# A change to a kernel

A Trainium2 kernel in raw Bass. Each change is traced through the code before it is run; then its result is given, and at the end why.

## The inputs

From the reference program:

~~~python
kernel_name = 'mk_early_fusion_d1_tok_img1024_r4_8daf4b'
~~~

The reference program's inputs, by name, type and shape:

~~~text
x: float32 [32, 3, 96, 96]
txt: float32 [32, 32, 256]
L0_tok_ln1_g: float32 [768]
L0_tok_ln1_b: float32 [768]
L0_tok_W_proj: float32 [768, 256]
L0_tok_b_proj: float32 [256]
L0_tok_ln2_g: float32 [256]
L0_tok_ln2_b: float32 [256]
L0_tok_cls_token: float32 [1, 1, 256]
L0_tok_pos_emb: float32 [1, 37, 256]
L0_attn_q_w: float32 [16, 64, 256]
L0_attn_q_b: float32 [16, 1, 64]
L0_attn_k_w: float32 [16, 64, 256]
L0_attn_k_b: float32 [16, 1, 64]
L0_attn_v_w: float32 [16, 64, 256]
L0_attn_v_b: float32 [16, 1, 64]
L0_attn_l_w: float32 [256, 1024]
L0_attn_l_b: float32 [1, 256]
L0_ffn_w_g: float32 [256, 8]
L0_ffn_c_fc: float32 [8, 256, 1024]
L0_ffn_c_proj: float32 [8, 1024, 256]
~~~

## The kernel

This version passes the check below. Parts that the changes do not touch are left out, as marked.

~~~python
from contextlib import ExitStack
import concourse.bass as bass
from concourse import mybir
F32 = mybir.dt.float32
F32R = mybir.dt.float32r
BF16 = mybir.dt.bfloat16
I32 = mybir.dt.int32
U32 = mybir.dt.uint32
ALU = mybir.AluOpType
ACT = mybir.ActivationFunctionType
AX = mybir.AxisListType.X
BATCH, SEQ, D = 32, 69, 256
NPATCH, NTXT, PD = 36, 32, 768
HEADS, HD = 16, 64
NEXP, FF, TOPK = 8, 1024, 2
TOKENS = BATCH * SEQ
CAP = TOPK * 5 * TOKENS // (4 * NEXP)
CAP += CAP % 2
EPS = 1e-5
SCALE = HD ** -0.5
KD = D // 128
KP = PD // 128
KF = FF // 128
PAIRS = HEADS // 2
PT = BATCH * NPATCH // 128
PIECES = range(2, 8)
PIECE = 3 * HEADS * HD // len(PIECES)
BPG = 4
GROUPS = BATCH // BPG
GT = BPG * SEQ
TPG = 3
TR = GT // TPG
TILES = GROUPS * TPG
NQKV = 3 * PAIRS
START = [*range(8), *range(16, 20), *range(8, 16), *range(20, NQKV)]
UNITS = 2 * BPG
UH = HEADS // 2
UP = UH // 2
ROW = D + 1 + NEXP
NSLOT = NEXP * CAP
XR = CAP // 6
XT = CAP // XR
HALVES = ((0, CAP // 2 + CAP // 2 % 2), (CAP // 2 + CAP // 2 % 2, CAP))
CHOICES = TOPK * NEXP
PICKS = 11
PLACED = 5
FOUND = 4
FAR = 1 << 20
def runs(first, count):
    found = []
    for b in range(BPG):
        n = 0
        while n < count:
            t, r = divmod(b * SEQ + first + n, TR)
            m = min(count - n, TR - r)
            found.append((b, n, r, t, m))
            n += m
    return found
POS_RUNS = runs(0, 1 + NPATCH)
PATCH_RUNS = runs(1, NPATCH)
TEXT_RUNS = runs(1 + NPATCH, NTXT)
class Step:
    def __init__(self, i, k=None, span=1):
        self.i, self.k, self.span = i, k, span
    def of(self, f):
        if self.k is None:
            return f(self.i)
        return self.k * (f(self.i + self.span) - f(self.i)) + f(self.i)
def sweep(eng, body, n, head, tail, span):
    for i in range(head):
        body(Step(i))
    with eng.Fori(0, (n - head - tail) // span) as k:
        for i in range(head, head + span):
            body(Step(i, k, span))
    for i in range(n - tail, n):
        body(Step(i))
def wait(eng, sem, step, f):
    assert step.k is None or f(step.i) >= 0
    if step.k is not None or f(step.i) > 0:
        eng.wait_ge(sem, step.of(f))
def wait_apart(eng, sem, step, f):
    wait(eng, sem, step, f)
    if step.k is not None:
        eng.nop(nofuse=True)
def bank_uses():
    order = [("xt", 0, c) for c in range(KD)] + [("qkv", 0, c) for c in START]
    for g in range(GROUPS + 1):
        for u in range(UNITS):
            order += group_uses(g, u)
    return {use: (n % 2, n // 2 + 1) for n, use in enumerate(order)}
def qkv_of(u):
    first = (0, 0, 5, 8, 12, 15, 19, 22, NQKV)
    return range(first[u], first[u + 1])
# ... lines 94 to 106 left out
def program(nc, patches, txt, ln1_g, ln1_b, w_proj, b_proj, ln2_g, ln2_b, cls, pos,
            w_qkv, b_qkv, w_l, b_l, w_g, c_fc, c_proj, ident_in, out):
    USE = bank_uses()
    z_dram = nc.dram_tensor("patch_rows", (PT * 128, D), F32, kind="Internal").ap()
    slots_dram = nc.dram_tensor("slot_rows", (TOPK * NSLOT, ROW), F32, kind="Internal").ap()
    ctx = ExitStack()
    with ctx:
        def sb(name, shape, dt=F32, stack=ctx):
            return stack.enter_context(nc.sbuf_tensor(name, shape, dt))
        def sem(name):
            return ctx.enter_context(nc.semaphore(name))
        pair = [ctx.enter_context(nc.psum_tensor(f"pair{i}", [128, 2, 512], F32)) for i in range(2)]
        shared = [ctx.enter_context(nc.psum_tensor(f"shared{i}", [128, 512], F32)) for i in range(2)]
        vt_ps = ctx.enter_context(nc.psum_tensor("vt_ps", [128, 512], F32))
        ct_ps = ctx.enter_context(nc.psum_tensor("ct_ps", [128, 512], F32))
        ident = sb("ident", [128, 128])
        rows = sb("rows", [TR, TILES, D])
        ids = sb("ids", [TR, TILES, 1], I32)
        xg1 = sb("xg1", [XR, XT, ROW])
        pos_sb = sb("pos_sb", [TR, TPG, D])
        tri = sb("tri", [TR, TR], BF16)
        ones = sb("ones", [TR, XR], BF16)
        half = sb("half", [128, TPG])
        minus1 = sb("minus1", [TR, TPG])
        expert = sb("expert", [TR, TPG, NEXP])
        limit = sb("limit", [XR, TPG, TOPK, NEXP])
        place_of = sb("place_of", [XR, NEXP, XT])
        sent = sb("sent", [TR, TPG, ROW])
        logits = sb("logits", [TR, TPG, NEXP])
        is_top = sb("is_top", [TR, TPG, NEXP])
# ... lines 137 to 141 left out
        e_gap = sb("e_gap", [TR, TPG])
        denom = sb("denom", [TR, TPG])
        prob = sb("prob", [TR, TOPK, TPG])
# ... lines 145 to 173 left out
        zb_sb = sb("zb_sb", [128, D], F32, bmem)
        with ExitStack() as amem:
            pT_hi = [sb(f"pT_hi{i}", [128, KP, 128], F32R, amem) for i in range(2)]
            pT_lo = [sb(f"pT_lo{i}", [128, KP, 128], F32R, amem) for i in range(2)]
            a_stat = sb("a_stat", [128, 2, 6], F32, amem)
            a_mv = sb("a_mv", [128, 2], F32, amem)
            a_rs = sb("a_rs", [128, 1], F32, amem)
            wp_g = sb("wp_g", [128, KP, D], F32, amem)
            g1_sb = sb("g1_sb", [128, KP], F32, amem)
            b1_sb = sb("b1_sb", [128, KP], F32, amem)
        flat0 = qkv[0][:, :, :].rearrange("p c n -> p (c n)")
        flat1 = qkv[1][:, :, :].rearrange("p c n -> p (c n)")
        wq_raw = flat1[:, 0:KD * NQKV * 128].rearrange("p (k n) -> p k n", k=KD)
        wl_raw = flat0[:, 0:PAIRS * D].rearrange("p (k n) -> p k n", k=PAIRS)
        at = PAIRS * D
        wp_raw = flat0[:, at:at + KP * D].rearrange("p (k n) -> p k n", k=KP)
        at += KP * D
        patch = [flat0[:, at + i * PD:at + (i + 1) * PD] for i in range(2)]
        at += 2 * PD
        b1_wide = flat0[:, at:at + KP * 128].rearrange("p (k n) -> p k n", k=KP)
        wp_hi = ctx_hi[:, :, :].rearrange("p c n -> p (c n)")[:, 0:KP * D].rearrange("p (k n) -> p k n", k=KP)
        wp_lo = ctx_lo[:, :, :].rearrange("p c n -> p (c n)")[:, 0:KP * D].rearrange("p (k n) -> p k n", k=KP)
# ... lines 196 to 226 left out
            xg = [sb("xg0", [XR, XT, ROW], F32, cmem), xg1]
            yrow = [sb(f"yrow{i}", [XR, XT, D], F32, cmem) for i in range(2)]
        s_const, s_wp, s_small, s_wll = (sem(n) for n in ("s_const", "s_wp", "s_small", "s_wll"))
        s_wql = [sem(f"s_wql{i}") for i in range(2)]
        s_patch = [sem(f"s_patch{i}") for i in range(2)]
        s_pos, s_ident, s_wq_lo2 = (sem(n) for n in ("s_pos", "s_ident", "s_wq_lo2"))
        s_a_rs, s_z_rs, s_n_rs, s_m_rs, s_half = (sem(n) for n in ("s_a_rs", "s_z_rs", "s_n_rs", "s_m_rs", "s_half"))
        s_rest_rows = sem("s_rest_rows")
        s_zdma = [sem(f"s_zdma{i}") for i in range(2)]
        s_rows = [sem(f"s_rows{i}") for i in range(2)]
        s_a_ln, s_pn, s_pT, s_pT_hi, s_pT_lo, s_z, s_z1, s_zn, s_zrow, s_wp_s, s_wp_hi, s_wp_lo, s_b1w, s_bw, s_zb = (
            sem(n) for n in ("s_a_ln", "s_pn", "s_pT", "s_pT_hi", "s_pT_lo", "s_z", "s_z1", "s_zn", "s_zrow",
                             "s_wp_s", "s_wp_hi", "s_wp_lo", "s_b1w", "s_bw", "s_zb"))
        s_z_ln, s_zmul = sem("s_z_ln"), sem("s_zmul")
        s_wq_hi, s_wq_lo, s_wl_hi, s_wl_lo = (sem(n) for n in ("s_wq_hi", "s_wq_lo", "s_wl_hi", "s_wl_lo"))
        s_full = [sem(f"s_full{i}") for i in range(2)]
        s_free = [sem(f"s_free{i}") for i in range(2)]
        s_h, s_n_ln, s_xn, s_xT_hi, s_xT_lo, s_qkv = (sem(n) for n in ("s_h", "s_n_ln", "s_xn", "s_xT_hi", "s_xT_lo", "s_qkv"))
        s_vt, s_score, s_top, s_sub, s_exp, s_zs, s_zi, s_val, s_ctx, s_c_hi, s_c_lo = (
# ... lines 246 to 248 left out
        s_masks, s_pick, s_place, s_found, s_found_ix, s_chosen, s_rank, s_gap, s_egap, s_prob, s_x2c, s_fill, s_sent = (
            sem(n) for n in ("s_masks", "s_pick", "s_place", "s_found", "s_found_ix", "s_chosen", "s_rank", "s_gap", "s_egap",
                             "s_prob", "s_x2c", "s_fill", "s_sent"))
# ... lines 252 to 257 left out
        def use(kind, step, shift, c):
            bank = USE[(kind, step.i + shift, c)][0]
            return bank, lambda i: USE[(kind, i + shift, c)][1]
        def f32(ap):
            return ap.bitcast(F32)
        def piece(st):
            c = st.of(lambda i: (i - 2) * PIECE)
            return slice(c, c + PIECE) if st.k is None else bass.ds(c, PIECE)
        block = ctx.enter_context(nc.Block())
        @block.sync
        def _(sp):
            sp.dma_start(patch[0], patches[0]).then_inc(s_patch[0], 16)
            sp.dma_start(wp_raw, w_proj.rearrange("(k p) n -> p k n", p=128)).then_inc(s_wp, 16)
            sp.dma_start(ident[:, :], ident_in).then_inc(s_ident, 16)
            sp.dma_start(g1_sb[:, :], ln1_g).then_inc(s_small, 16)
            sp.dma_start(b1_sb[:, :], ln1_b).then_inc(s_small, 16)
            sp.dma_start(g2_sb[:, :], ln2_g.broadcast_to([128, D])).then_inc(s_small, 16)
            sp.dma_start(b2_sb[:, :], ln2_b.broadcast_to([128, D])).then_inc(s_small, 16)
            sp.dma_start(zb_sb[:, :], b_proj.broadcast_to([128, D])).then_inc(s_small, 16)
            sp.dma_start(patch[1], patches[1]).then_inc(s_patch[1], 16)
            sp.dma_start(bq_sb[:, :], b_qkv).then_inc(s_const, 16)
            sp.dma_start(bl_sb[:, :], b_l).then_inc(s_const, 16)
# ... lines 280 to 282 left out
            for b in range(BPG):
                t, r = divmod(b * SEQ, TR)
                sp.dma_start(every[r:r + 1, t, :, :], cls.unsqueeze(1).broadcast_to([1, GROUPS, D])).then_inc(s_rest_rows, 16)
            for b, n, r, t, m in TEXT_RUNS:
                sp.dma_start(every[r:r + m, t, :, :], txt_seq[b, n:n + m, :, :]).then_inc(s_rest_rows, 16)
# ... lines 288 to 291 left out
            def load_rows(st, shift):
                g = st.of(lambda i: i + shift)
                for n in range(2):
                    wait_apart(sp, s_zdma[(st.i + shift + n) % 2], st, lambda i: 16 * ((i + shift + n) // 2 + 1))
                if st.i + shift >= 2:
                    wait_apart(sp, s_rows[(st.i + shift) % 2], st, lambda i: 16 * len(PATCH_RUNS) * ((i + shift) // 2))
                for b, n, r, t, m in PATCH_RUNS:
                    sp.dma_start(rows[r:r + m, bass.ds(g * TPG + t, 1), 0:D],
                                 z_dram[bass.ds((g * BPG + b) * NPATCH + n, m), :].rearrange("(m o) d -> m o d", o=1))\
                      .then_inc(s_rows[(st.i + shift) % 2], 16)
            def stage_a(st):
                if st.i in PIECES:
                    w = piece(st)
                    sp.dma_start(wq_raw[:, :, w], w_qkv.rearrange("(k p) n -> p k n", p=128)[:, :, w])\
                      .then_inc(s_wql[st.i % 2], 16)
                if st.i + 2 < PT:
                    wait_apart(sp, s_pT, st, lambda i: i + 1)
                    j = st.of(lambda i: i + 2)
                    sp.dma_start(patch[st.i % 2], patches[bass.ds(j, 1), :, :].rearrange("o p n -> (o p) n"))\
                      .then_inc(s_patch[st.i % 2], 16)
                if PT - 2 <= st.i <= PT:
                    load_rows(Step(st.i), 2 - PT)
                if st.i >= 2:
                    j = st.of(lambda i: i - 2)
                    wait_apart(sp, s_zrow, st, lambda i: i - 1)
                    sp.dma_start(z_dram[bass.ds(j * 128, 128), :], z_row[st.i % 2][:, :]).then_inc(s_zdma[st.i % 2], 16)
# ... lines 318 to 332 left out
            def load_fc(e):
                sp.dma_start(raw_fc[:, :, :], c_fc[e].rearrange("o (k p) n -> p (o k) n", p=128)).then_inc(s_fcl, 16)
            def load_pj(e):
                sp.dma_start(raw_pj[:, :, :], c_proj[e].rearrange("o (k p) n -> p (o k) n", p=128)).then_inc(s_pjl, 16)
# ... lines 337 to 342 left out
            def stage_d(st):
                if st.i + 1 < NEXP:
                    nxt = st.of(lambda i: i + 1)
                    wait_apart(sp, s_fc_lo, st, lambda i: 4 * (i + 1))
                    load_fc(bass.ds(nxt, 1))
                    wait_apart(sp, s_pj_lo, st, lambda i: 4 * (i + 1))
                    load_pj(bass.ds(nxt, 1))
# ... lines 350 to 353 left out
        def _(pool):
            pool.memset(half[:, :], -0.5).then_inc(s_half, 1)
            pool.memset(pos_sb[:, :, :], 0.0).then_inc(s_pool, 1)
            pool.memset(xg[1][:, :, :], 0.0).then_inc(s_pool, 1)
            pool.wait_ge(s_pool, 2)
            pool.memset(xg[1][:, :, D:D + 1].bitcast(I32), FAR).then_inc(s_pool, 1)
            pool.memset(ones[:, :], 1.0).then_inc(s_masks, 1)
            pool.memset(tri[:, :], 1.0).then_inc(s_masks, 1)
            pool.memset(minus1[:, :], -1.0).then_inc(s_masks, 1)
            pool.wait_ge(s_masks, 3)
            pool.affine_select(out=tri[:, :], in_=tri[:, :], compare_op=ALU.is_gt, fill=0.0, base=0,
                               pattern=[[1, TR]], channel_multiplier=-1).then_inc(s_masks, 1)
            pool.iota(carry[:, :], pattern=[[NSLOT, TOPK], [CAP, NEXP]], base=0, channel_multiplier=0,
                      allow_small_or_imprecise_dtypes=True).then_inc(s_masks, 1)
            pool.iota(expert[:, :, :], pattern=[[0, TPG], [1, NEXP]], base=0, channel_multiplier=0,
                      allow_small_or_imprecise_dtypes=True).then_inc(s_masks, 1)
            pool.iota(limit[:, :, :, :], pattern=[[0, TPG], [NSLOT, TOPK], [CAP, NEXP]], base=CAP, channel_multiplier=0,
                      allow_small_or_imprecise_dtypes=True).then_inc(s_masks, 1)
            pool.iota(place_of[:, :, :], pattern=[[CAP, NEXP], [XR, XT]], base=0, channel_multiplier=1,
                      allow_small_or_imprecise_dtypes=True).then_inc(s_masks, 1)
            pool.iota(ids[:, :, :], pattern=[[TR, TILES], [0, 1]], base=0, channel_multiplier=1).then_inc(s_masks, 1)
            def root(rs, st, ready, f, done):
                wait(pool, ready, st, f)
                pool.tensor_tensor(rs, rs, half[0:rs.shape[0], 0:rs.shape[1]], ALU.pow).then_inc(done, 1)
            def add_positions(st, shift):
                g = st.of(lambda i: i + shift)
                wait(pool, s_rows[(st.i + shift) % 2], st, lambda i: 16 * len(PATCH_RUNS) * ((i + shift) // 2 + 1))
                r = rows[:, g * TPG:(g + 1) * TPG, 0:D] if st.k is None else rows[:, bass.ds(g * TPG, TPG), 0:D]
                pool.tensor_tensor(r, r, pos_sb[:, :, :], ALU.add).then_inc(s_h, 1)
            def root_in(st, shift):
                root(n_rs[:, :], st, s_n_ln, lambda i: 3 * (i + shift + 1), s_n_rs)
            def stage_a(st):
                if st.i == PT - 1:
                    pool.wait_ge(s_pos, 16 * len(POS_RUNS))
                    pool.wait_ge(s_rest_rows, 16 * (BPG + len(TEXT_RUNS)))
                    add_positions(Step(0), 0)
                if st.i == PT:
                    root_in(Step(0), 0)
                if st.i + 1 < PT:
                    root(a_rs[:, :], st, s_a_ln, lambda i: 3 * (i + 2), s_a_rs)
                if st.i >= 2:
                    p = st.i % 2
                    wait(pool, s_zn, st, lambda i: i - 1)
                    pool.tensor_tensor(z_row[p][:, :], z_row[p][:, :], g2_sb[:, :], ALU.mult).then_inc(s_zmul, 1)
                    wait(pool, s_zmul, st, lambda i: i - 1)
                    pool.tensor_tensor(z_row[p][:, :], z_row[p][:, :], b2_sb[:, :], ALU.add).then_inc(s_zrow, 1)
                if 1 <= st.i <= PT:
                    root(z_rs[:, :], st, s_z_ln, lambda i: 3 * i, s_z_rs)
                if st.i in PIECES:
                    w = piece(st)
                    wait(pool, s_wq_hi, st, lambda i: i - 1)
                    pool.tensor_tensor(wq_lo[:, 0, w], wq_raw[:, 0, w], f32(wq_hi[:, 0, w]), ALU.subtract)\
                        .then_inc(s_wq_lo, 1)
            pool.wait_ge(s_half, 1)
            root(a_rs[:, :], Step(0), s_a_ln, lambda i: 3, s_a_rs)
            pool.wait_ge(s_small, 80)
            sweep(pool, stage_a, PT + 2, 3, 4, 2)
            def root_mid(st, shift):
                if st.i + shift >= 1:
                    wait_apart(pool, s_sent, st, lambda i: 16 * TOPK * TPG * (i + shift))
                root(m_rs[:, :], st, s_m_ln, lambda i: 3 * (i + shift + 1), s_m_rs)
                g = st.of(lambda i: i + shift)
                t = slice(g * TPG, (g + 1) * TPG) if st.k is None else bass.ds(g * TPG, TPG)
                pool.tensor_copy(sent[:, :, D:D + 1].bitcast(I32), ids[:, t, :]).then_inc(s_x2c, 1)
            def weigh(st, shift):
                def before(n):
                    wait(pool, s_prob, st, lambda i: 6 * (i + shift) + n)
                wait(pool, s_pick, st, lambda i: PICKS * (i + shift + 1))
                pool.tensor_tensor(gap[:, :], best[:, 1, :], best[:, 0, :], ALU.subtract).then_inc(s_gap, 1)
                wait(pool, s_egap, st, lambda i: i + shift + 1)
                pool.tensor_tensor(denom[:, :], e_gap[:, :], minus1[:, :], ALU.subtract).then_inc(s_prob, 1)
                before(1)
                pool.tensor_tensor(prob[:, 0, :], denom[:, :], minus1[:, :], ALU.pow).then_inc(s_prob, 1)
                before(2)
                pool.tensor_tensor(prob[:, 1, :], prob[:, 0, :], e_gap[:, :], ALU.mult).then_inc(s_prob, 1)
                before(3)
                for k in range(TOPK):
                    pool.tensor_tensor(part[:, k, :, :], chosen[:, :, k, :],
                                       prob[:, k, :].unsqueeze(2).broadcast_to([TR, TPG, NEXP]), ALU.mult).then_inc(s_prob, 1)
                before(5)
                pool.tensor_tensor(sent[:, :, D + 1:], part[:, 0, :, :], part[:, 1, :, :], ALU.add).then_inc(s_prob, 1)
            def send(st, shift):
                wait(pool, s_prob, st, lambda i: 6 * (i + shift + 1))
                wait(pool, s_place, st, lambda i: PLACED * (i + shift + 1))
                wait(pool, s_x2c, st, lambda i: i + shift + 1)
# ... lines 439 to 447 left out
            def stage_b(st):
# ... lines 449 to 457 left out
                if st.i == 0:
                    pool.wait_ge(s_masks, 9)
                    pool.wait_ge(s_fill, 16 * TOPK * NEXP)
            add_positions(Step(0), 1)
# ... lines 462 to 466 left out
            def fetch(st, shift):
                p = (st.i + shift) % 2
                wait_apart(pool, s_found_ix, st, lambda i: i + shift + 1)
                for t in range(XT):
                    pool.indirect_dma_start(xg[p][:, t, :], None, slots_dram,
                                            bass.IndirectOffsetOnAxis(ap=found_ix[p][:, t:t + 1].bitcast(U32), axis=0),
                                            bounds_check=TOPK * NSLOT - 1, oob_is_err=False).then_inc(s_xg[p], 16)
            pool.wait_ge(s_sent, 16 * TOPK * TILES)
            fetch(Step(0), 0)
            def stage_d(st):
                p = st.i % 2
                wait(pool, s_added, st, lambda i: 16 * XT * i)
                if st.i == 0:
                    pool.wait_ge(s_h2_out, 16 * GROUPS)
                if st.i + 1 < NEXP:
                    fetch(st, 1)
                for t in range(XT):
                    wait_apart(pool, s_yrow, st, lambda i: XT * i + t + 1)
                    pool.indirect_dma_start(out, bass.IndirectOffsetOnAxis(ap=xg[p][:, t, D:D + 1].bitcast(U32), axis=0),
                                            yrow[p][:, t, :], None, bounds_check=TOKENS - 1, oob_is_err=False,
                                            compute_op=ALU.add).then_inc(s_added, 16)
            sweep(pool, stage_d, NEXP, 1, 1, 2)
        @block.scalar
        def _(act):
            act.wait_ge(s_wp_s, KP)
            act.activation(wp_hi, wp_g[:, :, :], ACT.Copy).then_inc(s_wp_hi, 1)
            def stage_a(st):
                if st.i < PT:
                    p = st.i % 2
                    wait(act, s_pT, st, lambda i: i + 1)
                    wait(act, s_z, st, lambda i: i - 1)
                    for h in range(2):
                        act.activation(pT_hi[p][:, 3 * h:3 * h + 3, :],
                                       pair[p][:, h, 0:384].rearrange("p (k n) -> p k n", k=3), ACT.Copy)\
                            .then_inc(s_pT_hi, 1)
                if st.i in PIECES:
                    w = piece(st)
                    wait(act, s_wql[st.i % 2], st, lambda i: 16 * (i // 2))
                    act.activation(wq_hi[:, :, w], wq_raw[:, :, w], ACT.Copy).then_inc(s_wq_hi, 1)
                if st.i in (PT - 1, PT):
                    act.wait_ge(s_wll, 16)
                    w = slice((st.i - PT + 1) * 4, (st.i - PT + 2) * 4)
                    act.activation(wl_hi[:, w, :], wl_raw[:, w, :], ACT.Copy).then_inc(s_wl_hi, 1)
            sweep(act, stage_a, PT + 2, 3, 4, 2)
            def put_qkv(st, shift, c):
                bank, nth = use("qkv", st, shift, c)
                wait(act, s_full[bank], st, nth)
                act.activation(qkv[(st.i + shift) % 2][:, c, :], shared[bank][:, 0:GT], ACT.Identity,
                               bias=bq_sb[:, c:c + 1]).then_inc(s_free[bank], 1)
            def put_xT(st, shift):
                for c in range(KD):
                    bank, nth = use("xt", st, shift, c)
                    wait(act, s_full[bank], st, nth)
                    act.activation(xT_hi[:, c, :], shared[bank][:, 0:GT], ACT.Copy).then_inc(s_xT_hi, 1)
            def put_exp(st, u):
                n = lambda i: UNITS * i + u + 1
                wait(act, s_sub, st, lambda i: n(i) + 1)
                e = expo[(u + 1) % 2][:, :, :]
                act.activation(e, e, ACT.Exp, scale=SCALE).then_inc(s_exp, 1)
            def put_ctx(st, u):
                wait(act, s_ctx, st, lambda i: UNITS * i + u + 1)
                act.activation(ctx_hi[:, UP * (u % 2):UP * (u % 2 + 1), SEQ * (u // 2):SEQ * (u // 2 + 1)],
                               ct_ps[:, 0:UP * SEQ].rearrange("p (k n) -> p k n", k=UP), ACT.Copy)\
                    .then_inc(s_c_hi, 1)
            def put_y(st, shift):
                for c in range(KD):
                    bank, nth = use("proj", st, shift, c)
                    wait(act, s_full[bank], st, nth)
                    act.activation(yT[:, c, :], shared[bank][:, 0:GT], ACT.Identity,
                                   bias=bl_sb[:, c:c + 1]).then_inc(s_free[bank], 1)
            def put_gap(st, shift):
                wait(act, s_gap, st, lambda i: i + shift + 1)
                act.activation(e_gap[:, :], gap[:, :], ACT.Exp).then_inc(s_egap, 1)
            def put_x2T(st, shift):
                for c in range(KD):
                    bank, nth = use("x2t", st, shift, c)
                    wait(act, s_full[bank], st, nth)
                    act.activation(x2T[:, c, :], shared[bank][:, 0:GT], ACT.Copy).then_inc(s_free[bank], 1)
            act.wait_ge(s_const, 48)
            act.wait_ge(s_wl_lo, 2)
# ... lines 547 to 580 left out
            def split_fc(st, shift, q):
                wait(act, s_fcl, st, lambda i: 16 * (i + shift + 1))
                wait(act, s_mid, st, lambda i: KF * (i + shift))
                w = slice(q * FF // 4, (q + 1) * FF // 4)
                act.activation(fc_hi[:, :, w], raw_fc[:, :, w], ACT.Copy).then_inc(s_fc_hi, 1)
            def split_pj(st, q):
                wait(act, s_pjl, st, lambda i: 16 * (i + 1))
                wait(act, s_y, st, lambda i: XT * i)
                w = slice(q * KF // 4, (q + 1) * KF // 4)
                act.activation(pj_hi[:, w, :], raw_pj[:, w, :], ACT.Copy).then_inc(s_pj_hi, 1)
            def put_xe(st, shift):
                for n in range(2 * KD):
                    c, h = n // 2, n % 2
                    wait(act, s_xe, st, lambda i: 2 * KD * (i + shift) + n + 1)
                    bank = (vt_ps, ct_ps)[h]
                    act.activation(xe_hi[:, c, h * 3 * XR:(h + 1) * 3 * XR], bank[:, 0:3 * XR], ACT.Copy)\
                        .then_inc(s_xe_hi, 1)
# ... lines 598 to 615 left out
        def _(dve):
            def norm_patches(st, shift):
                p = (st.i + shift) % 2
                wait(dve, s_patch[p], st, lambda i: 16 * ((i + shift) // 2 + 1))
                x = patch[p]
                for h in range(2):
                    stats = dve.bn_stats(a_stat[:, h, :], x[:, h * 384:(h + 1) * 384])
                stats.then_inc(s_a_ln, 1)
                wait_apart(dve, s_a_ln, st, lambda i: 3 * (i + shift) + 1)
                dve.bn_aggr(a_mv[:, :], a_stat[:, :, :].rearrange("p a b -> p (a b)")).then_inc(s_a_ln, 1)
                wait(dve, s_a_ln, st, lambda i: 3 * (i + shift) + 2)
                dve.tensor_scalar(a_rs[:, :], a_mv[:, 1:2], EPS, None, ALU.add).then_inc(s_a_ln, 1)
            def norm_patches_end(st, shift):
                p = (st.i + shift) % 2
                x = patch[p]
                wait(dve, s_a_rs, st, lambda i: i + shift + 1)
                dve.tensor_scalar(x, x, a_mv[:, 0:1], a_rs[:, 0:1], ALU.subtract, ALU.mult).then_inc(s_pn, 1)
            def low_patches(st):
                p = st.i % 2
                for h in range(2):
                    wait(dve, s_pT_hi, st, lambda i: 2 * i + h + 1)
                    dve.tensor_tensor(pT_lo[p][:, 3 * h:3 * h + 3, :],
                                      pair[p][:, h, 0:384].rearrange("p (k n) -> p k n", k=3),
                                      f32(pT_hi[p][:, 3 * h:3 * h + 3, :]), ALU.subtract).then_inc(s_pT_lo, 1)
            def norm_z(st):
                p = (st.i - 1) % 2
                z = z_row[p][:, :]
                wait(dve, s_z, st, lambda i: i)
                wait(dve, s_zdma[p], st, lambda i: 16 * ((i - 1) // 2))
                dve.tensor_tensor(z, shared[p][:, 0:D], zb_sb[:, :], ALU.add).then_inc(s_z1, 1)
                wait(dve, s_z1, st, lambda i: i)
                dve.bn_stats(z_stat[:, :], z).then_inc(s_z_ln, 1)
                wait_apart(dve, s_z_ln, st, lambda i: 3 * (i - 1) + 1)
                dve.bn_aggr(z_mv[:, :], z_stat[:, :]).then_inc(s_z_ln, 1)
                wait(dve, s_z_ln, st, lambda i: 3 * (i - 1) + 2)
                dve.tensor_scalar(z_rs[:, :], z_mv[:, 1:2], EPS, None, ALU.add).then_inc(s_z_ln, 1)
            def norm_z_end(st):
                z = z_row[st.i % 2][:, :]
                wait(dve, s_z_rs, st, lambda i: i - 1)
                dve.tensor_scalar(z, z, z_mv[:, 0:1], z_rs[:, 0:1], ALU.subtract, ALU.mult).then_inc(s_zn, 1)
            def rows_of(st, shift):
                g = st.of(lambda i: i + shift)
                if st.k is None:
                    return [rows[:, g * TPG + t, 0:D] for t in range(TPG)]
                return [rows[:, bass.ds(g * TPG + t, 1), 0:D].rearrange("p o d -> p (o d)") for t in range(TPG)]
            def norm_in(st, shift):
# ... lines 662 to 670 left out
                wait(dve, s_n_ln, st, lambda i: 3 * (i + shift) + 2)
                dve.tensor_scalar(n_rs[:, :], n_mv[:, :, 1], EPS, None, ALU.add).then_inc(s_n_ln, 1)
            def norm_in_end(st, shift):
                src = rows_of(st, shift)
                wait(dve, s_n_rs, st, lambda i: i + shift + 1)
                for t in range(TPG):
                    done = dve.tensor_scalar(xn[:, t, :], src[t], n_mv[:, t, 0:1], n_rs[:, t:t + 1],
                                             ALU.subtract, ALU.mult)
                done.then_inc(s_xn, 1)
            norm_patches(Step(0), 0)
            norm_patches_end(Step(0), 0)
            dve.wait_ge(s_wp, 16)
            dve.wait_ge(s_small, 80)
            for k in range(KP):
                dve.tensor_scalar(wp_g[:, k, :], wp_raw[:, k, :], g1_sb[:, k:k + 1], None, ALU.mult).then_inc(s_wp_s, 1)
            dve.tensor_copy(b1_wide, b1_sb[:, :].unsqueeze(2).broadcast_to([128, KP, 128])).then_inc(s_b1w, 1)
            dve.wait_ge(s_wp_hi, 1)
            dve.tensor_tensor(wp_lo, wp_g[:, :, :], f32(wp_hi), ALU.subtract).then_inc(s_wp_lo, 1)
            dve.wait_ge(s_bw, 1)
            dve.tensor_tensor(zb_sb[:, :], zb_sb[:, :], vt_ps[:, 0:D], ALU.add).then_inc(s_zb, 1)
            dve.wait_ge(s_zb, 1)
            def stage_a(st):
                if st.i + 1 < PT:
                    norm_patches(st, 1)
                if st.i >= 2:
                    norm_z_end(st)
                if st.i < PT:
                    low_patches(st)
                if st.i + 1 < PT:
                    norm_patches_end(st, 1)
                if 1 <= st.i <= PT:
                    norm_z(st)
                if st.i == PT - 1:
                    norm_in(Step(0), 0)
                if st.i == PT:
                    norm_in_end(Step(0), 0)
                if st.i in PIECES:
                    w = piece(st)
                    wait(dve, s_wq_hi, st, lambda i: i - 1)
                    dve.tensor_tensor(wq_lo[:, 1, w], wq_raw[:, 1, w], f32(wq_hi[:, 1, w]), ALU.subtract)\
                        .then_inc(s_wq_lo2, 1)
                if st.i in (PT - 1, PT):
                    dve.wait_ge(s_wl_hi, st.i - PT + 2)
                    w = slice((st.i - PT + 1) * 4, (st.i - PT + 2) * 4)
                    dve.tensor_tensor(wl_lo[:, w, :], wl_raw[:, w, :], f32(wl_hi[:, w, :]), ALU.subtract)\
                        .then_inc(s_wl_lo, 1)
            sweep(dve, stage_a, PT + 2, 3, 4, 2)
            def low_xT(st, shift):
                for c in range(KD):
                    bank, nth = use("xt", st, shift, c)
                    wait(dve, s_xT_hi, st, lambda i: KD * (i + shift) + c + 1)
                    dve.tensor_tensor(xT_lo[:, c, :], shared[bank][:, 0:GT], f32(xT_hi[:, c, :]), ALU.subtract)\
                        .then_inc(s_xT_lo, 1)
                    dve.wait_ge(s_xT_lo, st.of(lambda i: KD * (i + shift) + c + 1))
                    dve.sem_inc(s_free[bank], 1)
# ... lines 726 to 735 left out
            def weigh_values(st, u):
                wait(dve, s_exp, st, lambda i: UNITS * i + u + 1)
                dve.tensor_reduce(zsum[:, :], expo[u % 2][:, :, :], AX, ALU.add).then_inc(s_zs, 1)
                wait(dve, s_zs, st, lambda i: UNITS * i + u + 1)
                dve.reciprocal(zinv[:, :], zsum[:, :]).then_inc(s_zi, 1)
# ... lines 741 to 747 left out
            def low_ctx(st, u):
                at = (slice(None), slice(UP * (u % 2), UP * (u % 2 + 1)), slice(SEQ * (u // 2), SEQ * (u // 2 + 1)))
                wait(dve, s_c_hi, st, lambda i: UNITS * i + u + 1)
                dve.tensor_tensor(ctx_lo[at], ct_ps[:, 0:UP * SEQ].rearrange("p (k n) -> p k n", k=UP),
                                  f32(ctx_hi[at]), ALU.subtract).then_inc(s_c_lo, 1)
            def residual(st, shift):
                g = st.of(lambda i: i + shift)
                parts = ((0, 1), (1, TPG))
                for n, (a, b) in enumerate(parts):
                    bank, nth = use("ytr", st, shift, n)
                    wait(dve, s_full[bank], st, nth)
                    src = rows[:, g * TPG + a:g * TPG + b, 0:D] if st.k is None else rows[:, bass.ds(g * TPG + a, b - a), 0:D]
                    dve.tensor_tensor(h2[:, a:b, :], shared[bank][0:TR, 0:(b - a) * D].rearrange("p (t d) -> p t d", d=D),
                                      src, ALU.add).then_inc(s_free[bank], 1)
# ... lines 762 to 775 left out
            def norm_mid_end(st, shift):
                wait(dve, s_m_rs, st, lambda i: i + shift + 1)
                for t in range(TPG):
                    done = dve.tensor_scalar(sent[:, t, 0:D], h2[:, t, :], m_mv[:, t, 0:1], m_rs[:, t:t + 1],
                                             ALU.subtract, ALU.mult)
                done.then_inc(s_x2, 1)
            def put_logits(st, shift):
                bank, nth = use("logit", st, shift, 0)
                wait(dve, s_h2_out, st, lambda i: 16 * (i + shift + 1))
                wait(dve, s_full[bank], st, nth)
                dve.tensor_copy(logits[:, :, :], shared[bank][0:TR, 0:TPG * NEXP].rearrange("p (t e) -> p t e", e=NEXP))\
                    .then_inc(s_free[bank], 1)
# ... lines 788 to 790 left out
                def before(n):
                    wait(dve, s_pick, st, lambda i: PICKS * (i + shift) + n)
                def wide(ap):
                    return ap.unsqueeze(2).broadcast_to([TR, TPG, NEXP])
# ... lines 795 to 820 left out
                def before(n):
                    wait(dve, s_place, st, lambda i: PLACED * (i + shift) + n)
# ... lines 823 to 896 left out
            def index(st, shift):
                e = st.of(lambda i: i + shift)
                src = found[:, e, :] if st.k is None else found[:, bass.ds(e, 1), :].rearrange("p o t -> p (o t)")
                dve.tensor_copy(found_ix[(st.i + shift) % 2][:, :], src).then_inc(s_found_ix, 1)
            index(Step(0), 0)
            def low_fc(st, shift, q):
                wait(dve, s_fc_hi, st, lambda i: 4 * (i + shift) + q + 1)
                w = slice(q * FF // 4, (q + 1) * FF // 4)
                dve.tensor_tensor(fc_lo[:, :, w], raw_fc[:, :, w], f32(fc_hi[:, :, w]), ALU.subtract).then_inc(s_fc_lo, 1)
            def low_pj(st, q):
                wait(dve, s_pj_hi, st, lambda i: 4 * i + q + 1)
                w = slice(q * KF // 4, (q + 1) * KF // 4)
                dve.tensor_tensor(pj_lo[:, w, :], raw_pj[:, w, :], f32(pj_hi[:, w, :]), ALU.subtract).then_inc(s_pj_lo, 1)
            def low_xe(st, shift, c):
                for h in range(2):
                    n = 2 * c + h
                    w = slice(h * 3 * XR, (h + 1) * 3 * XR)
                    wait(dve, s_xe_hi, st, lambda i: 2 * KD * (i + shift) + n + 1)
                    dve.tensor_tensor(xe_lo[:, c, w], (vt_ps, ct_ps)[h][:, 0:3 * XR], f32(xe_hi[:, c, w]), ALU.subtract)\
                        .then_inc(s_xe_lo, 1)
# ... lines 917 to 920 left out
            def stage_d(st):
# ... lines 922 to 925 left out
                def put_y(t):
                    wait(dve, s_y, st, lambda i: XT * i + t + 1)
                    w = xg[p][:, t, col:col + 1] if st.k is None else xg[p][:, t, bass.ds(col, 1)]
                    dve.tensor_scalar(yrow[p][:, t, :], shared[t % 2][0:XR, 0:D], w, None, ALU.mult).then_inc(s_yrow, 1)
                for f in range(KF):
                    wait(dve, s_gelu, st, lambda i: KF * i + f + 1)
# ... lines 932 to 957 left out
        def _(pe):
            def three(dst, terms, first=True, last=True):
                for n, (l_hi, l_lo, r_hi, r_lo) in enumerate(terms):
                    pe.matmul(dst, l_hi, r_hi, start=(first and n == 0), stop=False)
                    pe.matmul(dst, l_hi, r_lo, start=False, stop=False)
                    done = pe.matmul(dst, l_lo, r_hi, start=False, stop=(last and n == len(terms) - 1))
                return done
            def turn_patches(st, shift):
                p = (st.i + shift) % 2
                wait(pe, s_pn, st, lambda i: i + shift + 1)
                wait(pe, s_pT_lo, st, lambda i: 2 * (i + shift - 1))
                for k in range(KP):
                    done = pe.transpose(pair[p][:, k // 3, k % 3 * 128:(k % 3 + 1) * 128],
                                        patch[p][:, k * 128:(k + 1) * 128], ident[:, :])
                done.then_inc(s_pT, 1)
            def project(st):
                p = st.i % 2
                wait(pe, s_pT_lo, st, lambda i: 2 * (i + 1))
                wait(pe, s_z1, st, lambda i: i - 1)
                three(shared[p][:, 0:D], [(pT_hi[p][:, k, :], pT_lo[p][:, k, :], wp_hi[:, k, :], wp_lo[:, k, :])
                                          for k in range(KP)]).then_inc(s_z, 1)
            pe.wait_ge(s_ident, 16)
            turn_patches(Step(0), 0)
            pe.wait_ge(s_b1w, 1)
            for k in range(KP):
                done = pe.matmul(vt_ps[:, 0:D], b1_wide[:, k, :], wp_raw[:, k, :], start=(k == 0), stop=(k == KP - 1))
            done.then_inc(s_bw, 1)
            pe.wait_ge(s_wp_lo, 1)
            def stage_a(st):
                if st.i + 1 < PT:
                    turn_patches(st, 1)
                if st.i < PT:
                    project(st)
            sweep(pe, stage_a, PT + 2, 3, 4, 2)
            def free(st, kind, shift, c):
                bank, nth = use(kind, st, shift, c)
                wait(pe, s_free[bank], st, lambda i: nth(i) - 1)
                return bank
            def taken(st, kind, shift, blocks):
                for bank in range(2):
                    mine = [c for c in blocks if USE[(kind, st.i + shift, c)][0] == bank]
                    if mine:
                        wait(pe, s_free[bank], st, lambda i: USE[(kind, i + shift, mine[-1])][1])
            def ready(st, kind, nxt, shift):
                if use(kind, st, shift, KD - 1)[0] != use(nxt, st, shift, 0)[0]:
                    taken(st, kind, shift, [KD - 1])
            def turn_x(st, shift, blocks=range(KD)):
                wait(pe, s_xn, st, lambda i: i + shift + 1)
                for c in blocks:
                    bank = free(st, "xt", shift, c)
                    for t in range(TPG):
                        done = pe.transpose(shared[bank][:, t * TR:(t + 1) * TR], xn[:, t, c * 128:(c + 1) * 128],
                                            ident[0:TR, 0:TR])
                    done.then_inc(s_full[bank], 1)
            def project_qkv(st, shift, c):
                if c == 0:
                    wait(pe, s_xT_lo, st, lambda i: KD * (i + shift + 1))
                bank = free(st, "qkv", shift, c)
                w = slice(c * 128, (c + 1) * 128)
                three(shared[bank][:, 0:GT], [(wq_hi[:, k, w], wq_lo[:, k, w], xT_hi[:, k, :], xT_lo[:, k, :])
                                              for k in range(KD)]).then_inc(s_full[bank], 1)
            def turn_values(st, u):
                b, h = u // 2, u % 2
                blocks = range(2 * PAIRS + UP * h, 2 * PAIRS + UP * (h + 1))
                taken(st, "qkv", 0, blocks)
                wait(pe, s_val, st, lambda i: UNITS * i + u)
                for q, c in enumerate(blocks):
                    done = pe.transpose(vt_ps[0:SEQ, q * 128:(q + 1) * 128],
                                        qkv[st.i % 2][:, c, b * SEQ:(b + 1) * SEQ], ident[:, :])
                done.then_inc(s_vt, 1)
# ... lines 1028 to 1038 left out
            def context(st, u):
                wait(pe, s_exp, st, lambda i: UNITS * i + u + 1)
                wait(pe, s_val, st, lambda i: UNITS * i + u + 1)
                wait(pe, s_c_lo, st, lambda i: UNITS * i + u)
                for q in range(UP):
                    for e in range(2):
                        done = pe.matmul(ct_ps[HD * e:HD * (e + 1), q * SEQ:(q + 1) * SEQ], vals[u % 2][:, 2 * q + e, :],
                                         expo[u % 2][:, UP * e + q, :], start=True, stop=True)
                done.then_inc(s_ctx, 1)
            def project_out(st, shift):
                wait(pe, s_c_lo, st, lambda i: UNITS * (i + shift + 1))
                for c in range(KD):
                    bank = free(st, "proj", shift, c)
                    w = slice(c * 128, (c + 1) * 128)
                    three(shared[bank][:, 0:GT], [(wl_hi[:, k, w], wl_lo[:, k, w], ctx_hi[:, k, :], ctx_lo[:, k, :])
                                                  for k in range(PAIRS)]).then_inc(s_full[bank], 1)
            def turn_y(st, shift):
                ready(st, "proj", "ytr", shift)
                for n, tiles in enumerate((range(1), range(1, TPG))):
                    bank = free(st, "ytr", shift, n)
                    for t in tiles:
                        for c in range(KD):
                            at = (t - tiles[0]) * D + c * 128
                            done = pe.transpose(shared[bank][0:TR, at:at + 128], yT[:, c, t * TR:(t + 1) * TR], ident[:, :])
                    done.then_inc(s_full[bank], 1)
            def turn_x2(st, shift):
                wait(pe, s_x2, st, lambda i: i + shift + 1)
                for c in range(KD):
                    bank = free(st, "x2t", shift, c)
                    for t in range(TPG):
                        done = pe.transpose(shared[bank][:, t * TR:(t + 1) * TR], sent[:, t, c * 128:(c + 1) * 128],
                                            ident[0:TR, 0:TR])
                    done.then_inc(s_full[bank], 1)
            def logit(st, shift):
                ready(st, "x2t", "logit", shift)
                bank = free(st, "logit", shift, 0)
                for t in range(TPG):
                    for c in range(KD):
                        done = pe.matmul(shared[bank][0:TR, t * NEXP:(t + 1) * NEXP], x2T[:, c, t * TR:(t + 1) * TR],
                                         wg_sb[:, c, :], start=(c == 0), stop=(c == KD - 1))
                done.then_inc(s_full[bank], 1)
# ... lines 1080 to 1149 left out
            def multiply(st, t, blocks):
                r = slice(t * XR, (t + 1) * XR)
                return three(shared[t % 2][0:XR, 0:D],
                             [(act_hi[:, f, r], act_lo[:, f, r], pj_hi[:, f, :], pj_lo[:, f, :]) for f in blocks],
                             first=blocks[0] == 0, last=blocks[-1] == KF - 1)
# ... lines 1155 to 1179 left out
def kernel(x, txt, L0_tok_ln1_g, L0_tok_ln1_b, L0_tok_W_proj, L0_tok_b_proj, L0_tok_ln2_g, L0_tok_ln2_b,
# ... lines 1181 to 1185 left out
    def blocks(w):
        return np.asarray(w).reshape(PAIRS, 128, -1)
# ... lines 1188 to 1204 left out
    for name, a in inputs.items():
        arrays[name] = np.ascontiguousarray(a)
        args[name] = nc.dram_tensor(name, arrays[name].shape, mybir.dt.from_np(arrays[name].dtype), kind="ExternalInput").ap()
    out = nc.dram_tensor("out", (TOKENS, D), F32, kind="ExternalOutput").ap()
# ... lines 1209 to 1212 left out
~~~

## The check

Each version is built for the chip and then run in the instruction-level simulator with its race detector on. The run must end, and the outputs must be finite and agree with the reference within bounds. A version can fail by a data race, a semaphore race, a deadlock, NaN or inf, wrong values, a read of memory that it has not written, or a refusal by the build. The simulator fills memory that was never written with NaN and refuses most reads of bytes that still belong to an earlier tile. The race detector takes semaphore waits and drains, with what follows from them, as order. Queue order serves between TensorE's matmuls and transposes, except in the row-tile case below; on another engine it does not order a compute instruction's write after an earlier compute instruction's read, whatever the distance. It also counts as data races, when nothing orders them, two engines on one PSUM bank and 32-partition quadrant, reads included; two matmuls from different row tiles of one tiling mode into one bank and quadrant; and two Pool instructions in which different Q7 cores both read or both write the same 16 partitions, the cores being counted from each operand's start partition. A wait on an engine's compute instruction covers its earlier compute instructions. Most reads of SBUF or PSUM bytes last written under another tensor's name are refused, padding included.

## Change 1, to the kernel above

~~~diff
--- before.py
+++ after.py
@@ -127,7 +127,7 @@
         tri = sb("tri", [TR, TR], BF16)
         ones = sb("ones", [TR, XR], BF16)
         half = sb("half", [128, TPG])
-        minus1 = sb("minus1", [TR, TPG])
+        minus1 = sb("minus1", [128, TPG])
         expert = sb("expert", [TR, TPG, NEXP])
         limit = sb("limit", [XR, TPG, TOPK, NEXP])
         place_of = sb("place_of", [XR, NEXP, XT])
@@ -178,7 +178,7 @@
             a_stat = sb("a_stat", [128, 2, 6], F32, amem)
             a_mv = sb("a_mv", [128, 2], F32, amem)
             a_rs = sb("a_rs", [128, 1], F32, amem)
-            wp_g = sb("wp_g", [128, KP, D], F32, amem)
+            a_nb = sb("a_nb", [128, 1], F32, amem)
             g1_sb = sb("g1_sb", [128, KP], F32, amem)
             b1_sb = sb("b1_sb", [128, KP], F32, amem)
         flat0 = qkv[0][:, :, :].rearrange("p c n -> p (c n)")
@@ -230,13 +230,13 @@
         s_wql = [sem(f"s_wql{i}") for i in range(2)]
         s_patch = [sem(f"s_patch{i}") for i in range(2)]
         s_pos, s_ident, s_wq_lo2 = (sem(n) for n in ("s_pos", "s_ident", "s_wq_lo2"))
-        s_a_rs, s_z_rs, s_n_rs, s_m_rs, s_half = (sem(n) for n in ("s_a_rs", "s_z_rs", "s_n_rs", "s_m_rs", "s_half"))
+        s_a_rs, s_a_nb, s_z_rs, s_n_rs, s_m_rs, s_half = (sem(n) for n in ("s_a_rs", "s_a_nb", "s_z_rs", "s_n_rs", "s_m_rs", "s_half"))
         s_rest_rows = sem("s_rest_rows")
         s_zdma = [sem(f"s_zdma{i}") for i in range(2)]
         s_rows = [sem(f"s_rows{i}") for i in range(2)]
-        s_a_ln, s_pn, s_pT, s_pT_hi, s_pT_lo, s_z, s_z1, s_zn, s_zrow, s_wp_s, s_wp_hi, s_wp_lo, s_b1w, s_bw, s_zb = (
+        s_a_ln, s_pn, s_pT, s_pT_hi, s_pT_lo, s_z, s_z1, s_zn, s_zrow, s_wp_hi, s_wp_lo, s_b1w, s_bw, s_zb = (
             sem(n) for n in ("s_a_ln", "s_pn", "s_pT", "s_pT_hi", "s_pT_lo", "s_z", "s_z1", "s_zn", "s_zrow",
-                             "s_wp_s", "s_wp_hi", "s_wp_lo", "s_b1w", "s_bw", "s_zb"))
+                             "s_wp_hi", "s_wp_lo", "s_b1w", "s_bw", "s_zb"))
         s_z_ln, s_zmul = sem("s_z_ln"), sem("s_zmul")
         s_wq_hi, s_wq_lo, s_wl_hi, s_wl_lo = (sem(n) for n in ("s_wq_hi", "s_wq_lo", "s_wl_hi", "s_wl_lo"))
         s_full = [sem(f"s_full{i}") for i in range(2)]
@@ -380,6 +380,12 @@
                 wait(pool, s_rows[(st.i + shift) % 2], st, lambda i: 16 * len(PATCH_RUNS) * ((i + shift) // 2 + 1))
                 r = rows[:, g * TPG:(g + 1) * TPG, 0:D] if st.k is None else rows[:, bass.ds(g * TPG, TPG), 0:D]
                 pool.tensor_tensor(r, r, pos_sb[:, :, :], ALU.add).then_inc(s_h, 1)
+            def root_patches(st, shift):
+                root(a_rs[:, :], st, s_a_ln, lambda i: 3 * (i + shift + 1), s_a_rs)
+                pool.tensor_tensor(a_nb[:, :], a_mv[:, 0:1], minus1[:, 0:1], ALU.mult).then_inc(s_a_nb, 1)
+                wait(pool, s_a_nb, st, lambda i: 2 * (i + shift) + 1)
+                wait(pool, s_a_rs, st, lambda i: i + shift + 1)
+                pool.tensor_tensor(a_nb[:, :], a_nb[:, :], a_rs[:, :], ALU.mult).then_inc(s_a_nb, 1)
             def root_in(st, shift):
                 root(n_rs[:, :], st, s_n_ln, lambda i: 3 * (i + shift + 1), s_n_rs)
             def stage_a(st):
@@ -390,7 +396,7 @@
                 if st.i == PT:
                     root_in(Step(0), 0)
                 if st.i + 1 < PT:
-                    root(a_rs[:, :], st, s_a_ln, lambda i: 3 * (i + 2), s_a_rs)
+                    root_patches(st, 1)
                 if st.i >= 2:
                     p = st.i % 2
                     wait(pool, s_zn, st, lambda i: i - 1)
@@ -405,7 +411,8 @@
                     pool.tensor_tensor(wq_lo[:, 0, w], wq_raw[:, 0, w], f32(wq_hi[:, 0, w]), ALU.subtract)\
                         .then_inc(s_wq_lo, 1)
             pool.wait_ge(s_half, 1)
-            root(a_rs[:, :], Step(0), s_a_ln, lambda i: 3, s_a_rs)
+            pool.wait_ge(s_masks, 3)
+            root_patches(Step(0), 0)
             pool.wait_ge(s_small, 80)
             sweep(pool, stage_a, PT + 2, 3, 4, 2)
             def root_mid(st, shift):
@@ -421,9 +428,9 @@
                 wait(pool, s_pick, st, lambda i: PICKS * (i + shift + 1))
                 pool.tensor_tensor(gap[:, :], best[:, 1, :], best[:, 0, :], ALU.subtract).then_inc(s_gap, 1)
                 wait(pool, s_egap, st, lambda i: i + shift + 1)
-                pool.tensor_tensor(denom[:, :], e_gap[:, :], minus1[:, :], ALU.subtract).then_inc(s_prob, 1)
+                pool.tensor_tensor(denom[:, :], e_gap[:, :], minus1[0:TR, :], ALU.subtract).then_inc(s_prob, 1)
                 before(1)
-                pool.tensor_tensor(prob[:, 0, :], denom[:, :], minus1[:, :], ALU.pow).then_inc(s_prob, 1)
+                pool.tensor_tensor(prob[:, 0, :], denom[:, :], minus1[0:TR, :], ALU.pow).then_inc(s_prob, 1)
                 before(2)
                 pool.tensor_tensor(prob[:, 1, :], prob[:, 0, :], e_gap[:, :], ALU.mult).then_inc(s_prob, 1)
                 before(3)
@@ -488,8 +495,16 @@
             sweep(pool, stage_d, NEXP, 1, 1, 2)
         @block.scalar
         def _(act):
-            act.wait_ge(s_wp_s, KP)
-            act.activation(wp_hi, wp_g[:, :, :], ACT.Copy).then_inc(s_wp_hi, 1)
+            def norm_patches_end(st, shift):
+                p = (st.i + shift) % 2
+                wait(act, s_a_nb, st, lambda i: 2 * (i + shift + 1))
+                wait(act, s_a_rs, st, lambda i: i + shift + 1)
+                act.activation(patch[p], patch[p], ACT.Identity, scale=a_rs[:, 0:1], bias=a_nb[:, 0:1]).then_inc(s_pn, 1)
+            act.wait_ge(s_small, 80)
+            norm_patches_end(Step(0), 0)
+            act.wait_ge(s_wp, 16)
+            for k in range(KP):
+                act.activation(wp_hi[:, k, :], wp_raw[:, k, :], ACT.Copy, scale=g1_sb[:, k:k + 1]).then_inc(s_wp_hi, 1)
             def stage_a(st):
                 if st.i < PT:
                     p = st.i % 2
@@ -499,6 +514,8 @@
                         act.activation(pT_hi[p][:, 3 * h:3 * h + 3, :],
                                        pair[p][:, h, 0:384].rearrange("p (k n) -> p k n", k=3), ACT.Copy)\
                             .then_inc(s_pT_hi, 1)
+                if st.i + 1 < PT:
+                    norm_patches_end(st, 1)
                 if st.i in PIECES:
                     w = piece(st)
                     wait(act, s_wql[st.i % 2], st, lambda i: 16 * (i // 2))
@@ -621,15 +638,11 @@
                 for h in range(2):
                     stats = dve.bn_stats(a_stat[:, h, :], x[:, h * 384:(h + 1) * 384])
                 stats.then_inc(s_a_ln, 1)
+                wait(dve, s_pn, st, lambda i: i + shift)
                 wait_apart(dve, s_a_ln, st, lambda i: 3 * (i + shift) + 1)
                 dve.bn_aggr(a_mv[:, :], a_stat[:, :, :].rearrange("p a b -> p (a b)")).then_inc(s_a_ln, 1)
                 wait(dve, s_a_ln, st, lambda i: 3 * (i + shift) + 2)
                 dve.tensor_scalar(a_rs[:, :], a_mv[:, 1:2], EPS, None, ALU.add).then_inc(s_a_ln, 1)
-            def norm_patches_end(st, shift):
-                p = (st.i + shift) % 2
-                x = patch[p]
-                wait(dve, s_a_rs, st, lambda i: i + shift + 1)
-                dve.tensor_scalar(x, x, a_mv[:, 0:1], a_rs[:, 0:1], ALU.subtract, ALU.mult).then_inc(s_pn, 1)
             def low_patches(st):
                 p = st.i % 2
                 for h in range(2):
@@ -678,17 +691,12 @@
                                              ALU.subtract, ALU.mult)
                 done.then_inc(s_xn, 1)
             norm_patches(Step(0), 0)
-            norm_patches_end(Step(0), 0)
-            dve.wait_ge(s_wp, 16)
             dve.wait_ge(s_small, 80)
+            dve.tensor_copy(b1_wide, b1_sb[:, :].unsqueeze(2).broadcast_to([128, KP, 128])).then_inc(s_b1w, 1)
             for k in range(KP):
-                dve.tensor_scalar(wp_g[:, k, :], wp_raw[:, k, :], g1_sb[:, k:k + 1], None, ALU.mult).then_inc(s_wp_s, 1)
-            dve.tensor_copy(b1_wide, b1_sb[:, :].unsqueeze(2).broadcast_to([128, KP, 128])).then_inc(s_b1w, 1)
-            dve.wait_ge(s_wp_hi, 1)
-            dve.tensor_tensor(wp_lo, wp_g[:, :, :], f32(wp_hi), ALU.subtract).then_inc(s_wp_lo, 1)
-            dve.wait_ge(s_bw, 1)
-            dve.tensor_tensor(zb_sb[:, :], zb_sb[:, :], vt_ps[:, 0:D], ALU.add).then_inc(s_zb, 1)
-            dve.wait_ge(s_zb, 1)
+                dve.wait_ge(s_wp_hi, k + 1)
+                dve.scalar_tensor_tensor(wp_lo[:, k, :], wp_raw[:, k, :], g1_sb[:, k:k + 1], f32(wp_hi[:, k, :]),
+                                         ALU.mult, ALU.subtract).then_inc(s_wp_lo, 1)
             def stage_a(st):
                 if st.i + 1 < PT:
                     norm_patches(st, 1)
@@ -696,8 +704,10 @@
                     norm_z_end(st)
                 if st.i < PT:
                     low_patches(st)
-                if st.i + 1 < PT:
-                    norm_patches_end(st, 1)
+                if st.i == 1:
+                    dve.wait_ge(s_bw, 1)
+                    dve.tensor_tensor(zb_sb[:, :], zb_sb[:, :], vt_ps[:, 0:D], ALU.add).then_inc(s_zb, 1)
+                    dve.wait_ge(s_zb, 1)
                 if 1 <= st.i <= PT:
                     norm_z(st)
                 if st.i == PT - 1:
@@ -978,16 +988,17 @@
                                           for k in range(KP)]).then_inc(s_z, 1)
             pe.wait_ge(s_ident, 16)
             turn_patches(Step(0), 0)
-            pe.wait_ge(s_b1w, 1)
-            for k in range(KP):
-                done = pe.matmul(vt_ps[:, 0:D], b1_wide[:, k, :], wp_raw[:, k, :], start=(k == 0), stop=(k == KP - 1))
-            done.then_inc(s_bw, 1)
-            pe.wait_ge(s_wp_lo, 1)
+            pe.wait_ge(s_wp_lo, KP)
             def stage_a(st):
                 if st.i + 1 < PT:
                     turn_patches(st, 1)
                 if st.i < PT:
                     project(st)
+                if st.i == 0:
+                    pe.wait_ge(s_b1w, 1)
+                    for k in range(KP):
+                        done = pe.matmul(vt_ps[:, 0:D], b1_wide[:, k, :], wp_raw[:, k, :], start=(k == 0), stop=(k == KP - 1))
+                    done.then_inc(s_bw, 1)
             sweep(pe, stage_a, PT + 2, 3, 4, 2)
             def free(st, kind, shift, c):
                 bank, nth = use(kind, st, shift, c)
~~~

### Trace

1. The diff in order.
- `minus1` grows from [TR, TPG] to [128, TPG].
- `wp_g` leaves `amem`; `a_nb` [128, 1] enters it.
- Semaphore `s_a_nb` is added, `s_wp_s` removed.
- Pool: new `root_patches` (writes `a_rs`, `a_nb`, reads `a_mv`, `minus1`), used in the prologue and stage_a; extra wait `s_masks` 3; `minus1[0:TR, :]` in `weigh`.
- Scalar: `norm_patches_end` moves here; `wp_hi` is made per k with `scale=g1_sb`.
- Vector: `norm_patches` waits on `s_pn`; `wp_lo` is made per k by `scalar_tensor_tensor`; `b1_wide` moves up; the `zb_sb` update moves to stage 1.
- Tensor: waits `s_wp_lo` KP; bias matmuls into `vt_ps` move to the end of stage 0.

2. Constants: PT = 32·36/128 = 9, KP = 6, TR = 276/3 = 92. `sweep(…, PT + 2, 3, 4, 2)` runs steps 0, 1, 2 unrolled, a loop of two trips over (3,4) and (5,6), then 7 to 10. The guards `st.i == 0` and `st.i == 1` are hit only in the unrolled head. `minus1` keeps 12 bytes a partition; `wp_g` gives back 6 KiB and `a_nb` takes 4 bytes plus padding. Space shrinks and the semaphore count is unchanged.

3. Is `minus1` written over 128 partitions before `root_patches` reads it? `pool.memset(minus1[:, :], -1.0)` covers the new shape and is the third increment of `s_masks`. `pool.wait_ge(s_masks, 3)` already stands before `affine_select`, and its repeat can be met only by the same three memsets. `half` has `s_half`. All Pool operands start at partition 0, so each core keeps its own partitions. `minus1[0:TR, :]` matches `denom` and `e_gap` at [92, 3].

4. `root_patches` for patch n. `root` waits `s_a_ln` 3(n+1): for n = 0 that is 3, for n = 4 (stage 3) 15, for n = 8 (stage 7) 27. That count includes `bn_aggr` and the EPS add, so `a_mv` and `a_rs` are ready. The first multiply makes −mean and brings `s_a_nb` to 2n+1. The second waits 2n+1 and `s_a_rs` n+1, and brings 2n+2. The Trainium skill's GPSIMD page warns that consecutive Pool instructions are no barrier; both Pool-to-Pool dependences here have semaphore waits.

5. Can the next patch overwrite `a_nb`, `a_mv` or `a_rs` while they are in use? Vector, for patch n, waits `s_pn` ≥ n before `bn_aggr`. Patch 1 waits 1, patch 4 waits 4, patch 8 waits 8; patch 0 gives 0 and is skipped. `s_pn` = n means Scalar finished patch n−1, after it had waited `s_a_nb` 2n, which covers both Pool multiplies. So `a_mv` and `a_rs` are free, and Pool's new `a_nb` write follows through `s_a_ln`. The order is closed for Scalar's pointer reads too.

6. `a_stat` is written by `bn_stats` before the `s_pn` wait. Its earlier reader, `bn_aggr` of patch n−1, raised `s_a_ln` to 3(n−1)+2, which Vector waited for before the EPS add. Vector's own read of `a_mv` in that add raised it to 3n, and the next `bn_aggr` waits 3n+1. Both write-after-read pairs are ordered.

7. Scalar's in-place `activation(patch[p], patch[p], ACT.Identity, scale=…, bias=…)`: is the patch loaded, and are its statistics finished? `s_a_nb` follows from `s_a_ln`, which follows both `bn_stats` and Vector's `s_patch` wait. The transposes wait `s_pn` n+1, and the DMA refilling the buffer waits `s_pT`. The value is x·rs − mean·rs, the same normalisation. Pointer scale and bias are taken by ACTIVATE, which computes `func(scale * in + bias)`, as the Trainium skill's page "ScalarE: Activation LUTs" states.

8. Weights. Scalar waits `s_small` 80 (five loads of 16) and `s_wp` 16, then writes `wp_hi[:, k, :]` as wp·g1 rounded to F32R. Vector waits `s_wp_hi` k+1, values 1 to 6, and computes (wp·g1) − hi, in the argument order tensor, scalar, tensor. All operands are in SBUF from partition 0, so the different-quadrant hazard does not arise. Vector has no direct `s_wp` wait now; Scalar's wait before each `s_wp_hi` supplies it. The product is rebuilt from the same fp32 inputs, so hi + lo still represents the weight closely.

9. `b1_wide` and the bias matmuls. `b1_wide` needs `b1_sb`, covered by `s_small` 80. Tensor waits `s_wp_lo` 6, which implies `wp_raw` has landed, then `s_b1w` 1 before the six matmuls into `vt_ps`. The regions in `flat0` run `wl_raw` 0–2047, `wp_raw` 2048–3583, patches to 5119, `b1_wide` to 5887, below 24·276 = 6624. `put_qkv` writing `qkv[0]` follows `s_full` from later Tensor work, so moving the reads later by one stage does not meet that write.

10. `zb_sb` is first used by `norm_z` at stage 1. Vector stage 1 runs `norm_patches(2)`, `norm_z_end` skipped, `low_patches(1)`, then waits `s_bw`, adds `vt_ps`, waits `s_zb` 1, then `norm_z`. `vt_ps` is a bank of its own and the read follows `s_bw`; its next printed writer, `turn_values`, comes after Tensor has waited on later `s_z1` counts.

11. Does a cycle arise at the start? Vector `norm_patches(0)` gives `s_a_ln` 3; Pool gives `s_a_nb` 2; Scalar gives `s_pn` 1 without needing weights. Tensor then turns patch 0. Scalar makes `wp_hi`, Vector `wp_lo`, Tensor gets 6. Stage 0: Vector `norm_patches(1)` needs `s_pn` 1; Pool gives `s_a_nb` 4; Scalar, after splitting patch 0 (`s_pT` 1), gives `s_pn` 2; Tensor turns patch 1, waits `s_pT_lo` 2, projects, then runs the bias matmuls, so Vector's stage 1 `s_bw` wait is met.

12. A middle trip, stage 4. Vector's `norm_patches(5)` needs `s_pn` 5 from Scalar stage 3. Scalar stage 4 splits patch 4 (`s_pT` 5 from Tensor stage 3, `s_z` 3) before `norm_patches_end(5)`, which needs `s_a_nb` 12 from Pool's first work in stage 4. Pool reaches it after stage 3's `s_wq_hi` wait of 2, supplied at the end of Scalar stage 3, after `norm_patches_end(4)`, whose Pool input precedes that wait. Vector's `norm_z_end` needs `s_z_rs` 3 from Pool stage 3. Every need points to an earlier position. At stage 7 the last patch is 8, with `s_pn` 9; stage 8 adds none.

13. Later reuse of the `amem` bytes: those declarations are left out in part. On the printed lines, Vector's stage 8 `s_pT_hi` waits follow Scalar's last `a_nb` read, and Scalar's `s_a_nb` 18 covers Pool's. Hidden readers of `minus1` cannot be judged.

14. Nothing found fails. The riskiest new access is the rewriting of the single `a_nb`/`a_mv`/`a_rs` set while Scalar reads it, closed by `wait(dve, s_pn, st, lambda i: i + shift)`. Next is the late `zb_sb` update, closed by the `s_bw` and `s_zb` waits. A pass is forecast; the remaining doubt lies in left-out lines.

Verdict before the run: it passes the check (chance of passing: 88 in 100).

### Result

The version passed the check.

## Why change 1 passed

A near version failed with a data race:

~~~text
RaceCondition: Single-core race (core 0)
WRITE(a_mv) without proper synchronization with prior op READ(a_mv) which is Pool instruction #23, but this WRITE is only synchronized with Pool instructions through #21.
Prior Instruction I-525 :  PL TensorTensor out=[dt.float32@a_nb_set:[[1, 128], [1, 1]]] in=[dt.float32@a_mv_set:[[2, 128], [1, 1]], dt.float32@minus1_set:[[3, 128], [1, 1]]] op=AluOpType.mult  update:S[s_a_nb]++1
Current Instruction I-2242 : DVE BNStatsAggregate wait:S[s_a_ln]>=7 out=[dt.float32@a_mv_set:[[2, 128], [1, 2]]] in=[dt.float32@a_stat_set:[[12, 128], [1, 12]]]  update:S[s_a_ln]++1
~~~

From that version to this one:

~~~diff
--- before.py
+++ after.py
@@ -639,4 +639,5 @@
                     stats = dve.bn_stats(a_stat[:, h, :], x[:, h * 384:(h + 1) * 384])
                 stats.then_inc(s_a_ln, 1)
+                wait(dve, s_pn, st, lambda i: i + shift)
                 wait_apart(dve, s_a_ln, st, lambda i: 3 * (i + shift) + 1)
                 dve.bn_aggr(a_mv[:, :], a_stat[:, :, :].rearrange("p a b -> p (a b)")).then_inc(s_a_ln, 1)
~~~

The change makes Pool read `a_mv` and gives Scalar the last step, while one `a_mv`, `a_rs`, `a_nb` set serves every patch. Vector's overwrite for patch n must therefore follow Pool's reads for patch n−1. The line `wait(dve, s_pn, st, lambda i: i + shift)` orders it: `s_pn` = n means Scalar ended patch n−1, after waiting `s_a_nb` 2n, which covers both Pool multiplies.

The near version lacks only that line. Its message names the pair: I-525, Pool's multiply reading `a_mv`, and I-2242, `bn_aggr` waiting `s_a_ln` >= 7. Since 7 = 3·2 + 1, this is patch 2, written at stage 1, so the reader is patch 1's multiply. Patch 1's own write was safe: Vector had first waited `s_wp_hi`, raised on Scalar after `norm_patches_end(Step(0), 0)`. For patch 2 the `s_a_ln` wait counts only Vector's own instructions, and `low_patches(0)` reaches back only to patch 0's normalisation. With the line, `s_pn` 2 is required there.

The rule, from the message and the check, is that an overwrite needs a semaphore path from the earlier read on another engine. The kernel before the change read `a_mv` on Vector in `norm_patches_end`; Pool did not touch it.

On a chip. No chip run of this version is shown, and a pass in the simulator leaves that open.

The trace in hindsight. The forecast was right. Step 5 decided it: it named the reuse of `a_mv`, `a_rs` and `a_nb` and closed it with the `s_pn` wait, the very line whose removal gives the race. Recounted, `s_pn` 1, 4 and 8 for patches 1, 4 and 8, `s_a_nb` 18 at the end, and two loop trips all hold. Step 9's bound of 6624 rests on the left-out shape of `qkv`; step 13 leaves the later reuse of `amem` and other readers of `minus1` open. The pass settles those doubts for the simulator only.

To carry over. When a statistic's consumer moves from the writer's own engine to others, check that the writer's next overwrite waits on a semaphore that covers the new engines' last read, beyond the first trip where a start-up wait may hide the gap.
